# A change to a kernel

A Trainium2 kernel in raw Bass for eight cores. Each change is traced through the code before it is run; then its result is given, and at the end why.

## The inputs

From the reference program:

~~~python
kernel_name = 'mk_flamingo_gated_d2_seqx_r4_2a418d'
~~~

The reference program's inputs, by name, type and shape, before any split over the cores:

~~~text
x: float32 [8, 100, 256]
ctx_768: float32 [8, 361, 192]
mask_BxS2_bk0: bool [8, 361]
g_xattn: float32 [2]
g_ffn: float32 [2]
L0_xattn_Wq: float32 [256, 512]
L0_xattn_Wk: float32 [192, 512]
L0_xattn_Wv: float32 [192, 512]
L0_xattn_Wo: float32 [512, 256]
L0_xattn_bo: float32 [256]
L0_ffn_wf: float32 [256, 256]
L0_ffn_uf: float32 [256, 256]
L0_ffn_bf: float32 [256]
L0_ffn_wi: float32 [256, 256]
L0_ffn_ui: float32 [256, 256]
L0_ffn_bi: float32 [256]
L0_ffn_wc: float32 [256, 256]
L0_ffn_uc: float32 [256, 256]
L0_ffn_bc: float32 [256]
L0_ffn_wo: float32 [256, 256]
L0_ffn_uo: float32 [256, 256]
L0_ffn_bo: float32 [256]
L0_ffn_in_c: float32 [256]
L1_xattn_ln_x_g: float32 [192]
L1_xattn_ln_x_b: float32 [192]
L1_xattn_ln_l_g: float32 [256]
L1_xattn_ln_l_b: float32 [256]
L1_xattn_qn_g: float32 [64]
L1_xattn_kn_g: float32 [64]
L1_xattn_Wq: float32 [256, 256]
L1_xattn_Wkv: float32 [512, 192]
L1_xattn_Wlkv: float32 [512, 256]
L1_xattn_Wo: float32 [256, 256]
L1_xattn_bo: float32 [256]
L1_ffn_router_w: float32 [32, 256]
L1_ffn_router_bias: float32 [32]
L1_ffn_gate_w: float32 [32, 128, 256]
L1_ffn_up_w: float32 [32, 128, 256]
L1_ffn_down_w: float32 [32, 256, 128]
L1_ffn_sgate_w: float32 [512, 256]
L1_ffn_sup_w: float32 [512, 256]
L1_ffn_sdown_w: float32 [256, 512]
~~~

## The kernel

This version passes the check below. Parts that the changes do not touch are left out, as marked.

~~~python
import concourse.bass as bass
from concourse import mybir
from contextlib import ExitStack
NCORES = 8
NB = 8
S = 100
D = 256
KD = D // 128
C = 192
CR = C - 128
L = 361
LE = L + 1
LT = 3
LP = LT * 128
LR = L - 2 * 128
H0 = 8
H1 = 4
DH = 64
I0 = H0 * DH
I1 = H1 * DH
NK1 = LP + S
NE = 32
NSH = 4
GROUP = 4
NGROUPS = (NSH + NE) // GROUP
PART = GROUP * D
EARLY_GROUPS = 2
BIG = 1e30
HEADS0 = NB * H0
LNX_G, LNX_B, LNL_G, LNL_B, QN_G, KN_G, IN_C, BF, BI, BC = 0, 2, 4, 6, 8, 9, 10, 12, 14, 16
NCOLS = 18
WF_, WI_, WC_, OVER_CELL, WO_, UO_ = 0, 1, 2, 3, 6, 7
# ... lines 33 to 39 left out
        for n, (key, kind) in enumerate(seq):
# ... lines 41 to 48 left out
    def bank(self, key):
        return self.banks[self.at[key]]
    def done(self, key):
        return self.at[key] + 1
    def emptied(self, key):
        return self.count[key]
    def before(self, key):
        at = self.at[key]
        same = [n for n in range(at) if self.banks[n] is self.banks[at]]
        return self.left[same[-1]] if same else None
def build(nc, x, consts_in, ctx, ctx_t, mask, rows, w0, wo0, wffn, wlat, wctx, wo1, wrt, wmoe, ident_in, out):
    F = mybir.dt.float32
    R = mybir.dt.float32r
    BF16 = mybir.dt.bfloat16
    ALU = mybir.AluOpType
    ACT = mybir.ActivationFunctionType
    AX = mybir.AxisListType
    with ExitStack() as stack, ExitStack() as early, ExitStack() as late:
        def sb(name, shape, dt=F, where=stack):
            return where.enter_context(nc.sbuf_tensor(name, shape, dt))
        def sem(name):
            return stack.enter_context(nc.semaphore(name))
        ident = sb("ident", [128, 128])
        ROWS = 4 + NE
# ... lines 73 to 77 left out
        unit = sb("unit", [128, 1])
# ... lines 79 to 82 left out
        mask8 = sb("mask8", [1, L], mybir.dt.uint8)
        maskb = sb("maskb", [1, NK1], BF16)
        bob = sb("bob", [S, 2, D])
        X = sb("X", [S, NB, D])
# ... lines 87 to 90 left out
        MV = sb("MV", [S, 4, NB, 2])
        RS = sb("RS", [S, 4, NB])
        P = sb("P", [S, 3, 512])
# ... lines 94 to 99 left out
        WF = sb("WF", [128, 8, KD, D])
# ... lines 101 to 119 left out
        def chunks(ap, k):
            return ap.rearrange("p (k n) -> p k n", k=k)
        w_raw = [sb(f"w_raw{i}", [128, 3 * PART]) for i in range(EARLY_GROUPS)]
        HALF = KD * I0 // 2
        raw_k, raw_v, raw_q = (w_raw[0][:, i * KD * I0:(i + 1) * KD * I0] for i in range(3))
        def half_of(slot, i):
            return chunks(slot[:, i * HALF:(i + 1) * HALF], KD)
        def in_slot1(lo, n, k):
            return chunks(w_raw[1][:, lo:lo + n], k)
# ... lines 129 to 136 left out
        cT = sb("cT", [128, 2, 2, LE], F, early)
        cTs = [sb(n, [128, 2, 2, LE], R, early) for n in ("cTH", "cTL")]
# ... lines 139 to 169 left out
        hid = PTs
        late.close()
        bank = [stack.enter_context(nc.psum_tensor(f"bank{i}", [128, 512], F)) for i in range(8)]
        def part(g, p):
            return w_raw[g][:, p * PART:(p + 1) * PART]
        names = ["ld_x", "ld_xrest", "ld_small", "ld_wv", "ld_wo", "ld_ctok", "ld_l1", "ld_wf", "ld_mask", "stored",
                 "init",
                 "link",
                 "plink",
                 "tanh_g", "whi", "zeroed", "biased", "k_split", "q_split", "wv_split", "wo_split", "ct_split",
                 "st0", "rs0", "xn0", "st1", "rs1", "xn1",
                 "j1", "e1a", "e1v", "h1",
                 "scored", "maxed", "expd", "ptd", "pt_a", "pt_v", "pvd", "normed",
                 "celld", "own_x", "own_t",
                 "cst", "crs", "cnd", "kss", "knd", "mask_set",
                 "hx_done", "thd", "st2", "rs2", "z2d", "ztd", "zt_a", "zt_v", "qkd", "vd", "sqd", "qss", "rqd", "qknd",
                 "qktd", "qt_v", "kt_a", "v_a", "scored1", "maxed1", "expd1", "ptd1", "pt1_a", "pt1_v", "pvd1", "normed1",
                 "otd1", "ot_v", "ot_a", "wod1", "st3", "rs3", "y3d", "ytd", "yt_v", "yt_a",
                 "logd", "lsub", "lexp", "w_done",
                 "gate_d", "up_d", "sild", "hidd", "downd", "summed"]
        sems = {n: sem(n) for n in names}
        (ld_x, ld_xrest, ld_small, ld_wv, ld_wo, ld_ctok, ld_l1, ld_wf, ld_mask, stored, init, link, plink,
         tanh_g, whi, zeroed, biased, k_split, q_split, wv_split, wo_split, ct_split, st0, rs0, xn0, st1, rs1, xn1, j1, e1a, e1v, h1,
         scored, maxed, expd, ptd, pt_a, pt_v, pvd, normed, celld, own_x, own_t, cst, crs, cnd, kss, knd, mask_set,
         hx_done, thd, st2, rs2, z2d, ztd, zt_a, zt_v, qkd, vd, sqd, qss, rqd, qknd, qktd, qt_v, kt_a, v_a,
         scored1, maxed1, expd1, ptd1, pt1_a, pt1_v, pvd1, normed1, otd1, ot_v, ot_a, wod1, st3, rs3, y3d, ytd, yt_v, yt_a,
         logd, lsub, lexp, w_done, gate_d, up_d, sild, hidd, downd, summed) = (sems[n] for n in names)
        ld_ct = [sem("ld_ct0"), sem("ld_ct1")]
        ld_wk = [sem("ld_wk0"), sem("ld_wk1")]
        ld_wq = [sem("ld_wq0"), sem("ld_wq1")]
        ld_we = [sem(f"ld_we{g}") for g in range(NGROUPS)]
        def around0(p, place):
            b, c = divmod(p, H0 // 2)
            n = b + 1
            table = {(0, 0): [("v", b, 2), ("ot", b - 1)], (0, 1): [("k", b, 2), ("q", b, 1), ("gc", b - 2)],
                     (1, 0): [("xt", n), ("wo", b - 1)], (1, 1): [("k", b, 3), ("k", n, 0)],
                     (2, 0): [("v", n, 0), ("x1", b - 1)], (2, 1): [("q", n, 0), ("gf", b - 1)],
                     (3, 0): [("k", n, 1)], (3, 1): [("v", n, 1), ("gi", b - 1)]}
            keys = [key for key in table[c, place] if 0 <= key[1] < NB and (key[0] not in ("xt", "q") or key[1] % 2 == 0)]
            if place == 1 and c and b == 2:
                keys.append(("ct", c - 1))
            if place == 1 and b == NB - 1:
                keys += [[("kv", 0)], [("kv", 1), ("kv", 2)], [], []][c]
            return keys
        BEFORE0 = [("xt", 0), ("k", 0, 0), ("q", 0, 0)]
        FIRST0 = [("k", 0, 1), ("v", 0, 0), ("v", 0, 1)]
        AFTER0 = [("ot", NB - 1), ("gc", NB - 2), ("wo", NB - 1)] + [("kt", i) for i in range(LT)] + [(n, NB - 1) for n in ("x1", "gf", "gi", "gc")]
        def left_by(key):
            if key[0] == "v":
                return "dve" if key[2] == LT - 1 else "act"
            if key[0] in ("wo", "ct"):
                return "dve"
            return "act" if key[0] in ("x1", "gf", "gi", "gc", "kv", "kt") else "both"
        J1 = Jobs([bank[i] for i in (4, 5, 0, 1, 6)], [bank[1], bank[6], bank[0]], [bank[i] for i in (4, 5, 3)],
                  [(key, left_by(key)) for key in BEFORE0 + FIRST0 + [k for p in range(HEADS0 // 2) for i in range(2) for k in around0(p, i)] + AFTER0])
        SBANK = [bank[2], bank[3]]
        AHEAD = len(SBANK)
        SB1 = [bank[2], bank[3], bank[0], bank[1]]
        PB1 = [bank[4], bank[5], bank[6], bank[7]]
        ZT, OT, YT = [bank[3], bank[0]], [bank[3], bank[4]], [bank[1], bank[3]]
        GATE, UP, DOWN = [bank[4], bank[5]], [bank[6], bank[7]], [bank[0], bank[1], bank[2], bank[3]]
        SUMS = 1 + NE
        block = stack.enter_context(nc.Block())
        @block.sync
        def _(sp):
            def load_ct(b):
                s = b % 2
                if b >= 2:
                    sp.wait_ge(ct_split, b - 1)
                sp.dma_start(cT[:, s, :, :], chunks(ctx_t[b], KD)).then_inc(ld_ct[s], 16)
            def load_half(slot, g, i, done):
                sp.dma_start(slot[:, i * HALF:(i + 1) * HALF], w0[g, i]).then_inc(done[i], 16)
            def load_group(g):
                sp.dma_start(w_raw[g][:, :], wmoe[g, :, :]).then_inc(ld_we[g], 16)
# ... lines 244 to 257 left out
            sp.dma_start(X[:, 2:NB, :], chunks(x[:, 2 * D:NB * D], NB - 2)).then_inc(ld_xrest, 16)
            sp.wait_ge(k_split, 2)
            sp.dma_start(raw_k, wo0).then_inc(ld_wo, 16)
            sp.dma_start(WF[:, :, :, :], wffn.rearrange("p (g k n) -> p g k n", g=8, k=KD)).then_inc(ld_wf, 16)
# ... lines 262 to 265 left out
            sp.dma_start(Wrt[:, :, :], chunks(wrt, KD)).then_inc(ld_l1, 16)
            sp.dma_start(mask8[:, :], mask).then_inc(ld_mask, 16)
            load_ct(2)
            sp.wait_ge(q_split, 2)
            sp.wait_ge(wv_split, 1)
            sp.wait_ge(wo_split, 1)
            load_group(0)
            for b in range(3, NB):
                load_ct(b)
            sp.wait_ge(j1, J1.done(("kt", LT - 1)))
            load_group(1)
            sp.wait_ge(pvd, HEADS0)
            sp.wait_ge(j1, J1.done(("wo", NB - 1)))
            for g in range(EARLY_GROUPS, NGROUPS):
                load_group(g)
# ... lines 281 to 284 left out
        def _(pool):
            chain = [0]
            def own_result(ins):
                chain[0] += 1
                ins.then_inc(plink, 1)
                pool.wait_ge(plink, chain[0])
            def power(dst, src, width):
                return pool.tensor_tensor(dst, src, nhalf[0:dst.shape[0], 0:width], ALU.pow)
            pool.memset(nhalf[:, :], -0.5).then_inc(init, 1)
            pool.memset(unit[:, :], 1.0).then_inc(init, 1)
            pool.memset(onesb[:, :], 1.0).then_inc(init, 1)
            pool.memset(twos[:, :], 2.0).then_inc(init, 1)
            def split_ct(b):
                s = b % 2
                pool.wait_ge(ld_ct[s], 16 * (b // 2 + 1))
                pool.wait_ge(ct_split, b)
                if b >= 2:
                    pool.wait_ge(j1, J1.done(("k", b - 2, H0 // 2 - 1)))
                own_result(pool.tensor_tensor(cTs[0][:, s, :, :], cT[:, s, :, :], unit[:, 0:1].unsqueeze(2).broadcast_to([128, 2, LE]), ALU.mult))
                pool.tensor_tensor(cTs[1][:, s, :, :], cT[:, s, :, :], cTs[0][:, s, :, :].bitcast(F), ALU.subtract).then_inc(ct_split, 1)
            pool.wait_ge(init, 4)
            def power0(b):
                pool.wait_ge(st0, b + 1)
                power(RS[:, 0, b:b + 1], MV[:, 0, b, 1:2], 1).then_inc(rs0, 1)
            def power1(b):
                pool.wait_ge(st1, b + 1)
                power(RS[:, 1, b:b + 1], MV[:, 1, b, 1:2], 1).then_inc(rs1, 1)
            def choose(dst, src, b, done):
                width = src.shape[0]
                if b == 0:
                    pool.tensor_scalar(dst, src, ownb[0:width, 0:1], None, ALU.mult).then_inc(done, 1)
                else:
                    n = 1
# ... lines 318 to 322 left out
                    own_result(pool.tensor_scalar(part, src, ownb[0:width, b:b + 1], None, ALU.mult))
                    pool.wait_ge(done, b)
                    pool.tensor_tensor(dst, dst, part, ALU.add).then_inc(done, 1)
                    pool.wait_ge(done, b + 1)
            def choose_x(b):
                pool.wait_ge(e1v, J1.emptied(("wo", b))[1])
                choose(Xo[:, :], X[:, b, :], b, own_x)
            def choose_t(b):
                pool.wait_ge(e1a, J1.emptied(("x1", b))[1])
                choose(xT2o[:, :, :], xT2[:, b % 2, :, :], b, own_t)
            power0(0)
            power0(1)
            pool.wait_ge(whi, 3)
            pool.tensor_tensor(Wq0L[:, :, 0:256], half_of(raw_q, 0), W0H[:, 2, :, 0:256].bitcast(F), ALU.subtract).then_inc(q_split, 1)
            pool.wait_ge(whi, 4)
            src = chunks(raw_v, KD)
            own_result(pool.tensor_tensor(Wkv0L[:, 1, :], src[:, 0, :], W0H[:, 1, 0, :].bitcast(F), ALU.subtract))
            pool.tensor_tensor(W0H[CR:128, 1, 1, :], src[CR:128, 1, :], W0H[CR:128, 1, 1, :].bitcast(F), ALU.subtract).then_inc(wv_split, 1)
            pool.wait_ge(whi, 6)
            pool.tensor_tensor(Wq0L[:, :, 256:512], half_of(raw_q, 1), W0H[:, 2, :, 256:512].bitcast(F), ALU.subtract).then_inc(q_split, 1)
            split_ct(1)
            pool.wait_ge(ld_wo, 16)
            wide = raw_k
            halves = [t[:, :, :].rearrange("p k n -> p (k n)") for t in Wo0]
            own_result(pool.tensor_tensor(halves[0], wide, unit[:, 0:1].broadcast_to(list(wide.shape)), ALU.mult))
            pool.tensor_tensor(halves[1], wide, halves[0].bitcast(F), ALU.subtract).then_inc(wo_split, 1)
            pool.wait_ge(ld_small, 16 * 4)
            pool.wait_ge(ld_mask, 16)
            pool.memset(maskb[:, L:LP], -BIG).then_inc(mask_set, 1)
            pool.memset(maskb[:, LP:NK1], 0.0).then_inc(mask_set, 1)
            pool.tensor_scalar(maskb[:, 0:L], mask8[:, :], BIG, -BIG, ALU.mult, ALU.add).then_inc(mask_set, 1)
            for b in range(NB):
                ahead = b % 2 == 0 and b + 2 < NB
                if ahead:
                    power0(b + 2)
                if b:
                    power1(b - 1)
                if b == 1:
                    pool.wait_ge(cst, 1)
                    power(rstdc[:, :], mvc[:, :, 1], LT).then_inc(crs, 1)
                if b + 2 < NB:
                    split_ct(b + 2)
                if ahead:
                    power0(b + 3)
                if b:
                    choose_x(b - 1)
                    choose_t(b - 1)
                if b == NB - 1:
                    pool.wait_ge(kss, 1)
                    own_result(power(rk[:, :], ssk[:, :], LT * H1))
                    view = kraw.rearrange("p t (h d) -> p t h d", d=DH)
                    for i in range(LT):
                        pool.tensor_tensor(view[:, i, :, :], view[:, i, :, :],
                                           rk[:, i * H1:(i + 1) * H1].unsqueeze(2).broadcast_to([128, H1, DH]), ALU.mult).then_inc(knd, 1)
            power1(NB - 1)
            choose_x(NB - 1)
            choose_t(NB - 1)
# ... lines 380 to 386 left out
        def _(pe):
            E1 = {"act": e1a, "dve": e1v}
            def empty(key):
                before = J1.before(key)
                if before:
                    pe.wait_ge(E1[before[0]], before[1])
            def emptied(key):
                eng, n = J1.emptied(key)
                pe.wait_ge(E1[eng], n)
            def product(dst, w, v, start, stop):
                pe.matmul(dst, w[0], v[0], start=start, stop=False)
                pe.matmul(dst, w[0], v[1], start=False, stop=False)
                return pe.matmul(dst, w[1], v[0], start=False, stop=stop)
            def pt_wait(g):
                pe.wait_ge(pt_v if g % 2 else pt_a, g // 2 + 1)
            def turn(g):
                pe.wait_ge(expd, g + 1)
                if g >= 2:
                    pt_wait(g - 2)
                for i in range(LT):
                    m = pe.transpose(bank[4 + g % 2][:, i * S:(i + 1) * S], P[:, g % 3, i * 128:(i + 1) * 128], ident[0:S, 0:S])
                m.then_inc(ptd, 1)
            def values0(g):
                b, h = divmod(g, H0)
                if h == 0:
                    for i in range(LT):
                        emptied(("v", b, i))
                pt_wait(g)
                if h == 0 and b:
                    pe.wait_ge(normed, b)
                for i, k in enumerate((128, 128, LR)):
                    m = pe.matmul(bank[7][0:S, h * DH:(h + 1) * DH], PTs[0:k, g % 2, i * S:(i + 1) * S],
                                  v0[0:k, b % 2, i, h * DH:(h + 1) * DH], start=i == 0, stop=i == LT - 1)
                m.then_inc(pvd, 1)
# ... lines 421 to 436 left out
            def turn_rows(dst, src, n):
                for k in range(n):
                    m = pe.transpose(dst[:, k * S:(k + 1) * S], src[:, k * 128:(k + 1) * 128], ident[0:S, 0:S])
                return m
            def gates_of_cell(key):
                name, b = key
                g, dst = {"gf": WF_, "gi": WI_, "gc": WC_}[name], J1.bank(key)
                for i in range(KD):
                    for k in range(KD):
                        pe.matmul(dst[:, i * S:(i + 1) * S], WF[:, OVER_CELL + g, k, i * 128:(i + 1) * 128], cell2[:, b % 2, k, :],
                                  start=i == 0 and k == 0, stop=False)
            def gates_of_x(dst, b, g):
                for i in range(KD):
                    for k in range(KD):
                        m = pe.matmul(dst[:, i * S:(i + 1) * S], WF[:, g, k, i * 128:(i + 1) * 128], xT2[:, b % 2, k, :],
                                      start=False, stop=i == k == KD - 1)
                return m
            def gates(dst, b, g):
                if b == NB - 1:
                    return gates_of_x(dst, b, g)
                for i in range(KD):
                    part = dst[:, i * S:(i + 1) * S]
                    for k in range(KD):
                        pe.matmul(part, WF[:, g, k, i * 128:(i + 1) * 128], xT2[:, b % 2, k, :], start=k == 0, stop=False)
                    for k in range(KD):
                        m = pe.matmul(part, WF[:, OVER_CELL + g, k, i * 128:(i + 1) * 128], cell2[:, b % 2, k, :], start=False, stop=k == KD - 1)
                return m
            def beside(key):
# ... lines 465 to 467 left out
                if name == "xt":
                    if b == 0:
                        pe.wait_ge(ld_x, 32)
                    pe.wait_ge(xn0, b + 2)
                    for k in range(KD):
                        for i in range(2):
                            m = pe.transpose(dst[:, (k * 2 + i) * S:(k * 2 + i + 1) * S], XN0[:, i, k * 128:(k + 1) * 128], ident[0:S, 0:S])
                elif name == "x1":
                    pe.wait_ge(xn1, b + 1)
                    m = turn_rows(dst, XN1[:, b % 2, :], KD)
                elif name == "k":
                    c = key[2]
                    pe.wait_ge(ct_split, b + 1)
                    if b == 0:
                        pe.wait_ge(k_split, 1 + c // 2)
                    cols = slice(c * 128, (c + 1) * 128)
                    cH, cL = (t[:, b % 2, :, :] for t in cTs)
                    product(dst[:, 0:LE], [W0H[:, 0, 0, cols], Wkv0L[:, 0, cols]], [cH[:, 0, :], cL[:, 0, :]], True, False)
                    pe.matmul(dst[:, 0:LE], W0H[:, 0, 1, cols], cH[:, 1, :], start=False, stop=False)
                    m = pe.matmul(dst[:, 0:LE], W0H[:, 0, 1, cols], cL[:, 1, :], start=False, stop=True)
                elif name == "v":
                    i = key[2]
                    n = min(128, L - i * 128)
                    if b == 0:
                        pe.wait_ge(wv_split, 1)
                    cH, cL = (t[:, b % 2, :, i * 128:i * 128 + n] for t in cTs)
                    product(dst[0:n, :], [cH[:, 0, :], cL[:, 0, :]], [W0H[:, 1, 0, :], Wkv0L[:, 1, :]], True, False)
                    pe.matmul(dst[0:n, :], cH[:, 1, :], W0H[:, 1, 1, :], start=False, stop=False)
                    m = pe.matmul(dst[0:n, :], cL[:, 1, :], W0H[:, 1, 1, :], start=False, stop=True)
                elif name == "q":
                    if b == 0:
                        pe.wait_ge(q_split, 1 + key[2])
                    emptied(("xt", b))
                    for i in range(2):
                        c = key[2] * 2 + i
# ... lines 503 to 508 left out
                elif name == "wo":
                    if b == 0:
                        pe.wait_ge(wo_split, 1)
                    emptied(("ot", b))
                    for c in range(4):
# ... lines 514 to 539 left out
            def keep_busy(n):
                for i in range(n):
                    pe.matmul(bank[3][0:S, :], P[:, 0, 0:S], P[:, 1, :], start=True, stop=True)
# ... lines 543 to 565 left out
            def keep_warm(n, free):
                for i in range(n):
                    pe.matmul(free[0:S, :], ident[:, 0:S], WF[:, 0, :, :], start=True, stop=True)
# ... lines 569 to 588 left out
            def turn_to(dsts, src):
                for k, dst in enumerate(dsts):
                    m = pe.transpose(dst[:, 0:S], src[:, k * 128:(k + 1) * 128], ident[0:S, 0:S])
                return m
# ... lines 593 to 646 left out
            def gate_up(g):
                pe.wait_ge(ld_we[g], 16)
                for p, (dst, ready, left) in enumerate(((GATE[g % 2], gate_d, sild), (UP[g % 2], up_d, hidd))):
                    w = part(g, p)
                    if g >= 2:
                        pe.wait_ge(left, g - 1)
                    for e in range(GROUP):
                        for k in range(KD):
                            at = (k * GROUP + e) * 128
                            m = pe.matmul(dst[:, e * S:(e + 1) * S], w[:, at:at + 128], yT[:, k, :], start=k == 0, stop=k == KD - 1)
                    m.then_inc(ready, 1)
            def down(g):
                w = part(g, 2)
                pe.wait_ge(hidd, g + 1)
                for e in range(GROUP):
                    if g:
                        pe.wait_ge(summed, 1 if g == 1 else 1 + (g - 2) * GROUP + e + 1)
                    dst = DOWN[e if g else 0]
                    m = pe.matmul(dst[0:S, 0:D], hid[:, g % 2, e * S:(e + 1) * S], w[:, e * D:(e + 1) * D],
                                  start=g > 0 or e == 0, stop=g > 0 or e == GROUP - 1)
                    if g or e == GROUP - 1:
                        m.then_inc(downd, 1)
# ... lines 669 to 677 left out
        def _(act):
            def job(key):
                act.wait_ge(j1, J1.done(key))
            def copy(dst, src, scale=1.0):
                return act.activation(dst, src, ACT.Copy, scale=scale)
            def high(dst, src):
                act.activation(dst, src, ACT.Copy).then_inc(whi, 1)
            def high_half(g, slot, i, loaded):
                act.wait_ge(loaded[i], 16)
                high(W0H[:, g, :, i * 256:(i + 1) * 256], half_of(slot, i))
            act.wait_ge(ld_ct[0], 16)
            high(cTs[0][:, 0, :, :], cT[:, 0, :, :])
            high_half(0, raw_k, 0, ld_wk)
            high_half(2, raw_q, 0, ld_wq)
            def exps(g):
                act.wait_ge(maxed, g + 1)
                if g >= 3:
                    act.wait_ge(ptd, g - 2)
                act.activation(P[:, g % 3, 0:L], SBANK[g % AHEAD][0:S, 0:L], ACT.Exp, bias=nmax[:, g:g + 1],
                               accum_out=esum[:, g:g + 1]).then_inc(expd, 1)
            def turned(g):
                act.wait_ge(ptd, g + 1)
                if g >= 2:
                    act.wait_ge(pvd, g - 1)
                copy(PTs[:, g % 2, 0:LT * S], bank[4 + g % 2][:, 0:LT * S]).then_inc(pt_a, 1)
            def beside(key):
                name, b = key[0:2]
                s = b % 2
                src = J1.bank(key)
                if left_by(key) == "dve":
                    return
                job(key)
                if name == "xt":
                    copy(xnT0[0][:, :, :], chunks(src[:, 0:4 * S], KD)).then_inc(h1, 1)
                elif name == "x1":
                    if b >= 2:
                        act.wait_ge(own_t, b - 1)
                    copy(xT2[:, s, :, :], chunks(src[:, 0:KD * S], KD), 2.0).then_inc(e1a, 1)
                elif name == "k":
                    if key[2] == 0 and b >= 2:
                        act.wait_ge(scored, H0 * (b - 1))
                    copy(kT0[0][:, s, key[2], :], src[:, 0:LE]).then_inc(h1, 1)
                elif name == "v":
                    if key[2] == 0 and b >= 2:
                        act.wait_ge(pvd, H0 * (b - 1))
                    copy(v0[:, s, key[2], :], src[:, :]).then_inc(e1a, 1)
                elif name == "q":
                    i = key[2] * 2
                    copy(qT0[0][:, b // 2 % 2, i:i + 2, :], chunks(src[:, 0:4 * S], 2), DH ** -0.5).then_inc(h1, 1)
                elif name == "ot":
                    copy(oTh[:, s, :, :], chunks(src[:, 0:4 * S], 4)).then_inc(h1, 1)
                elif name == "gf":
                    if b == 0:
                        act.wait_ge(biased, 1)
                    for i in range(KD):
                        m = act.activation(gate_fi[:, i, :], src[:, i * S:(i + 1) * S], ACT.Tanh, bias=half_bias[:, i:i + 1], scale=0.25)
                    m.then_inc(e1a, 1)
                elif name == "gi":
                    for i in range(KD):
                        m = act.activation(gate_fi[:, KD + i, :], src[:, i * S:(i + 1) * S], ACT.Tanh, bias=half_bias[:, KD + i:KD + i + 1], scale=0.25)
                    m.then_inc(e1a, 1)
                elif name == "gc":
                    for i in range(KD):
                        m = act.activation(gate_c[:, i, :], src[:, i * S:(i + 1) * S], ACT.Tanh, bias=colv[:, BC + i:BC + i + 1], scale=0.5)
                    m.then_inc(e1a, 1)
                elif name == "kv":
                    copy(kraw[:, b, :], src[:, 0:I1])
                    act.activation(ksq[:, b, :], src[:, 0:I1], ACT.Square)
                    copy(V1[:, b, :], src[:, I1:2 * I1]).then_inc(e1a, 1)
                elif name == "kt":
                    copy(kT1[:, :, b * 128:(b + 1) * 128], chunks(src[:, 0:D], KD)).then_inc(e1a, 1)
            for key in BEFORE0:
                if key == ("q", 0, 0):
# ... lines 751 to 754 left out
            for g in range(AHEAD):
                exps(g)
            for key in FIRST0:
                beside(key)
            high_half(0, raw_k, 1, ld_wk)
            high_half(2, raw_q, 1, ld_wq)
            act.wait_ge(ld_small, 16 * 4)
            act.activation(gains[:, :], rowb[:, 0:4], ACT.Tanh).then_inc(tanh_g, 1)
            for p in range(HEADS0 // 2):
                turned(2 * p)
                for key in around0(p, 0):
                    beside(key)
                if p + 1 < HEADS0 // 2:
                    exps(2 * p + 2)
                    exps(2 * p + 3)
                for key in around0(p, 1):
                    beside(key)
            for key in AFTER0:
                beside(key)
            act.wait_ge(hx_done, 1)
            act.activation(th[:, :], bank[2][0:S, 0:D], ACT.Tanh, scale=0.5).then_inc(thd, 1)
            act.wait_ge(ztd, 1)
            act.activation(zT[:, 1, :], ZT[1][:, 0:S], ACT.Identity, bias=colv[:, LNL_B + 1:LNL_B + 2],
                           scale=colv[:, LNL_G + 1:LNL_G + 2]).then_inc(zt_a, 1)
            act.wait_ge(qkd, 1)
            act.activation(sqs, bank[4][0:S, :], ACT.Square).then_inc(sqd, 1)
            act.wait_ge(vd, 1)
            copy(V1[0:S, LT, :], bank[5][0:S, 0:I1]).then_inc(v_a, 1)
            act.wait_ge(qktd, 1)
            copy(kT1[:, :, LP:NK1], chunks(bank[7][:, 0:KD * S], KD)).then_inc(kt_a, 1)
            for h in range(H1):
                g = HEADS0 + h
                act.wait_ge(maxed1, h + 1)
                act.activation(P1[h][:, 0:NK1], SB1[h][0:S, 0:NK1], ACT.Exp, bias=nmax[:, g:g + 1], accum_out=esum[:, g:g + 1]).then_inc(expd1, 1)
            for h in (0, 2):
                act.wait_ge(ptd1, h + 1)
                copy(PT1[h], PB1[h][:, 0:4 * S]).then_inc(pt1_a, 1)
            act.wait_ge(otd1, 1)
            copy(o1T[:, 1, :], OT[1][:, 0:S]).then_inc(ot_a, 1)
            act.wait_ge(ytd, 1)
            copy(yT[:, 1, :], YT[1][:, 0:S]).then_inc(yt_a, 1)
            act.wait_ge(lsub, 1)
            act.activation(logit[:, :], logit[:, :], ACT.Exp).then_inc(lexp, 1)
            def gated(g):
                act.wait_ge(gate_d, g + 1)
                if g >= 2:
                    act.wait_ge(hidd, g - 1)
                act.activation(sil[:, g % 2, :], GATE[g % 2][:, 0:GROUP * S], ACT.Silu).then_inc(sild, 1)
# ... lines 803 to 805 left out
        def _(dve):
            chain = [0]
            def own_result(ins):
                chain[0] += 1
                ins.then_inc(link, 1)
                dve.wait_ge(link, chain[0])
            def job(key):
                dve.wait_ge(j1, J1.done(key))
            def stats(src, p, b, done):
                mv = MV[:, p, b, :]
                own_result(dve.bn_stats(bn[:, :], src))
                own_result(dve.bn_aggr(mv, bn[:, :]))
                if p == 2:
                    dve.tensor_scalar(mv[:, 1:2], mv[:, 1:2], 1.0 + 1e-5, 1e-10, ALU.mult, ALU.add).then_inc(done, 1)
                else:
                    dve.tensor_scalar(mv[:, 1:2], mv[:, 1:2], 1e-5, None, ALU.add).then_inc(done, 1)
            def standardise(dst, src, p, b):
                return dve.tensor_scalar(dst, src, MV[:, p, b, 0:1], RS[:, p, b:b + 1], ALU.subtract, ALU.mult)
            def low(key, dst, src, hi):
                dve.wait_ge(h1, J1.high[key])
                return dve.tensor_tensor(dst, src, hi.bitcast(F), ALU.subtract)
            def low_part(dst, src, hi, n, done):
                dve.wait_ge(whi, n)
                dve.tensor_tensor(dst, src, hi.bitcast(F), ALU.subtract).then_inc(done, 1)
            dve.memset(P[:, :, :], 0.0).then_inc(zeroed, 1)
            def low_half_k(i, n):
                cols = slice(i * 256, (i + 1) * 256)
                src = half_of(raw_k, i)
                dve.wait_ge(whi, n)
                dve.tensor_tensor(Wkv0L[:, 0, cols], src[:, 0, :], W0H[:, 0, 0, cols].bitcast(F), ALU.subtract)
                dve.tensor_tensor(W0H[CR:128, 0, 1, cols], src[CR:128, 1, :], W0H[CR:128, 0, 1, cols].bitcast(F), ALU.subtract).then_inc(k_split, 1)
            def low_half_q(i, n):
                cols = slice(i * 256, (i + 1) * 256)
                low_part(Wq0L[:, :, cols], half_of(raw_q, i), W0H[:, 2, :, cols], n, q_split)
            def put_bias(b):
                dve.wait_ge(xn0, b + 1)
                own_result(dve.tensor_tensor(X[:, b, :], X[:, b, :], bob[:, 0, :], ALU.add))
            def maximum(g):
                dve.wait_ge(scored, g + 1)
                dve.tensor_reduce(nmax[:, g:g + 1], SBANK[g % AHEAD][0:S, 0:L], AX.X, ALU.max, negate=True).then_inc(maxed, 1)
            def turned(g):
                dve.wait_ge(ptd, g + 1)
                if g >= 2:
                    dve.wait_ge(pvd, g - 1)
                dve.tensor_copy(PTs[:, g % 2, 0:LT * S], bank[4 + g % 2][:, 0:LT * S]).then_inc(pt_v, 1)
            def normalise(b):
                g0 = b * H0
                dve.wait_ge(expd, g0 + H0)
                own_result(dve.reciprocal(esum[:, g0:g0 + H0], esum[:, g0:g0 + H0]))
                dve.wait_ge(pvd, g0 + H0)
                dve.tensor_tensor(osb[:, b % 2, :].rearrange("p (h d) -> p h d", d=DH), bank[7][0:S, :].rearrange("p (h d) -> p h d", d=DH),
                                  esum[:, g0:g0 + H0].unsqueeze(2).broadcast_to([S, H0, DH]), ALU.mult).then_inc(normed, 1)
            def beside(key):
                name, b = key[0:2]
                s = b % 2
                src = J1.bank(key)
                if left_by(key) == "act":
                    return
                if name == "xt":
                    low(key, xnT0[1][:, :, :], chunks(src[:, 0:4 * S], KD), xnT0[0][:, :, :]).then_inc(e1v, 1)
                elif name == "k":
                    c = key[2]
                    low(key, kT0[1][:, s, c, :], src[:, 0:LE], kT0[0][:, s, c, :]).then_inc(e1v, 1)
                elif name == "v":
                    job(key)
                    dve.tensor_copy(v0[0:LR, s, LT - 1, :], src[0:LR, :]).then_inc(e1v, 1)
                elif name == "q":
                    i = key[2] * 2
                    dve.wait_ge(h1, J1.high[key])
                    dve.scalar_tensor_tensor(out=qT0[1][:, b // 2 % 2, i:i + 2, :].rearrange("p k n -> p (k n)"), in0=src[:, 0:4 * S],
                                             scalar=DH ** -0.5, in1=qT0[0][:, b // 2 % 2, i:i + 2, :].bitcast(F).rearrange("p k n -> p (k n)"),
                                             op0=ALU.mult, op1=ALU.subtract).then_inc(e1v, 1)
                elif name == "ot":
                    low(key, oTl[:, s, :, :], chunks(src[:, 0:4 * S], 4), oTh[:, s, :, :]).then_inc(e1v, 1)
                elif name == "wo":
                    job(key)
                    dve.scalar_tensor_tensor(out=X[:, b, :], in0=src[0:S, 0:D], scalar=gains[0:S, 0:1], in1=X[:, b, :],
                                             op0=ALU.mult, op1=ALU.add).then_inc(e1v, 1)
                    dve.wait_ge(e1v, J1.emptied(key)[1])
                elif name == "ct":
                    job(key)
                    for k, r in ((0, 128), (1, CR)):
                        m = dve.tensor_scalar(cval[0:r, k, b * 128:(b + 1) * 128], src[0:r, k * 128:(k + 1) * 128],
                                              colv[0:r, LNX_G + k:LNX_G + k + 1], colv[0:r, LNX_B + k:LNX_B + k + 1], ALU.mult, ALU.add)
                    m.then_inc(e1v, 1)
            def new_cell(t):
                s = t % 2
                dve.wait_ge(e1a, J1.emptied(("gc", t))[1])
                dve.wait_ge(celld, t + 1)
                dve.scalar_tensor_tensor(out=kept[:, :, :], in0=gate_fi[:, 0:KD, :], scalar=1.0, in1=cell2[:, s, :, :], op0=ALU.add, op1=ALU.mult)
                own_result(dve.scalar_tensor_tensor(out=entered[:, :, :], in0=gate_fi[:, KD:2 * KD, :], scalar=1.0, in1=gate_c[:, :, :],
                                                    op0=ALU.add, op1=ALU.mult))
                dve.scalar_tensor_tensor(out=cell2[:, 1 - s, :, :], in0=kept[:, :, :], scalar=0.5, in1=entered[:, :, :],
                                         op0=ALU.mult, op1=ALU.add).then_inc(celld, 1)
            def x1_norm(b):
                dve.wait_ge(rs1, b + 1)
                standardise(XN1[:, b % 2, :], X[:, b, :], 1, b).then_inc(xn1, 1)
            dve.wait_ge(ld_x, 32)
            for b in range(2):
                stats(X[:, b, :], 0, b, st0)
            for b in range(2):
                dve.wait_ge(rs0, b + 1)
                standardise(XN0[:, b, :], X[:, b, :], 0, b).then_inc(xn0, 1)
            low_part(cTs[1][:, 0, :, :], cT[:, 0, :, :], cTs[0][:, 0, :, :], 1, ct_split)
            low_half_k(0, 2)
            for key in BEFORE0:
                beside(key)
            for g in range(AHEAD):
                maximum(g)
            for key in FIRST0:
                beside(key)
            low_half_k(1, 5)
            for p in range(HEADS0 // 2):
                b, c = divmod(p, H0 // 2)
                ahead = b % 2 == 0 and b + 2 < NB
                turned(2 * p + 1)
                for key in around0(p, 0):
                    beside(key)
                if p + 1 < HEADS0 // 2:
                    maximum(2 * p + 2)
                    maximum(2 * p + 3)
                if c == 3:
                    normalise(b)
                if c == 1 and b:
                    stats(X[:, b - 1, :], 1, b - 1, st1)
                for key in around0(p, 1):
                    beside(key)
                if c == 1 and b == 0:
                    dve.wait_ge(tanh_g, 1)
                    dve.tensor_scalar(half_bias[:, :], colv[:, BF:BF + 4], 0.5, None, ALU.mult).then_inc(biased, 1)
                    dve.tensor_scalar(qk_gain[:, :], colv[:, QN_G:QN_G + 1], colv[:, KN_G:KN_G + 1], DH ** -0.5, ALU.mult, ALU.mult)
                    dve.tensor_scalar(cell2[:, 0, :, :], colv[:, IN_C:IN_C + KD].unsqueeze(2).broadcast_to([128, KD, S]), 2.0, None, ALU.mult).then_inc(celld, 1)
                    dve.tensor_scalar(bob[:, 1, :], bob[:, 1, :], gains[0:S, 1:2], None, ALU.mult)
                    own_result(dve.tensor_scalar(bob[:, 0, :], bob[:, 0, :], gains[0:S, 0:1], None, ALU.mult))
                if c == 2 and b == 0:
                    put_bias(0)
                    put_bias(1)
                if c == 0 and b == 1:
# ... lines 944 to 949 left out
                    own_result(m)
                    dve.tensor_scalar(mvc[:, :, 1], mvc[:, :, 1], 1e-5, None, ALU.add).then_inc(cst, 1)
                if c == 0 and b == 2:
                    dve.wait_ge(crs, 1)
                    for i in range(LT):
                        m = dve.tensor_scalar(ctok[:, i, :], ctok[:, i, :], mvc[:, i, 0:1], rstdc[:, i:i + 1], ALU.subtract, ALU.mult)
                    m.then_inc(cnd, 1)
                if c == 2 and b == NB - 1:
                    dve.wait_ge(e1a, J1.emptied(("kv", LT - 1))[1])
                    own_result(dve.tensor_reduce(ssk[:, :], ksq.rearrange("p t (h d) -> p t h d", d=DH), AX.X, ALU.add))
                    dve.tensor_scalar(ssk[:, :], ssk[:, :], 1.0 / DH, 1e-16, ALU.mult, ALU.max).then_inc(kss, 1)
                if c == 1 and b:
                    x1_norm(b - 1)
                if c == 1 and b >= 2:
                    new_cell(b - 2)
                if c in (0, 2) and ahead:
                    n = b + 2 + c // 2
                    dve.wait_ge(ld_xrest, 16)
                    stats(X[:, n, :], 0, n, st0)
                if c >= 2 and ahead:
                    n = b + c
                    dve.wait_ge(rs0, n + 1)
                    standardise(XN0[:, n % 2, :], X[:, n, :], 0, n).then_inc(xn0, 1)
                    put_bias(n)
            for key in AFTER0:
                if key == ("wo", NB - 1):
                    new_cell(NB - 2)
                if key == ("x1", NB - 1):
                    stats(X[:, NB - 1, :], 1, NB - 1, st1)
                    x1_norm(NB - 1)
                beside(key)
            new_cell(NB - 1)
            dve.wait_ge(own_x, NB)
            dve.wait_ge(thd, 1)
# ... lines 984 to 990 left out
            dve.wait_ge(ztd, 1)
            dve.tensor_scalar(zT[:, 0, :], ZT[0][:, 0:S], colv[:, LNL_G:LNL_G + 1], colv[:, LNL_B:LNL_B + 1], ALU.mult, ALU.add).then_inc(zt_v, 1)
            heads = dict(d=DH)
            dve.wait_ge(sqd, 1)
# ... lines 995 to 998 left out
            dve.tensor_tensor(qkn.rearrange("p (h d) -> p h d", **heads), bank[4][0:S, :].rearrange("p (h d) -> p h d", **heads),
                              rq[:, :].unsqueeze(2).broadcast_to([S, 2 * H1, DH]), ALU.mult).then_inc(qknd, 1)
            dve.wait_ge(qktd, 1)
            dve.tensor_scalar(qT1[:, :, :], chunks(bank[6][:, 0:KD * S], KD), qk_gain[:, 0:1], None, ALU.mult).then_inc(qt_v, 1)
            for h in range(H1):
                g = HEADS0 + h
                dve.wait_ge(scored1, h + 1)
                dve.tensor_reduce(nmax[:, g:g + 1], SB1[h][0:S, 0:NK1], AX.X, ALU.max, negate=True).then_inc(maxed1, 1)
            for h in (1, 3):
                dve.wait_ge(ptd1, h + 1)
# ... lines 1009 to 1023 left out
            def hidden(g):
                dve.wait_ge(sild, g + 1)
                dve.wait_ge(up_d, g + 1)
                if g >= 2:
                    dve.wait_ge(downd, 1 + (g - 2) * GROUP)
                dve.tensor_tensor(hid[:, g % 2, :], UP[g % 2][:, 0:GROUP * S], sil[:, g % 2, :], ALU.mult).then_inc(hidd, 1)
            def add_shared():
                dve.wait_ge(downd, 1)
                dve.scalar_tensor_tensor(out=Xo[:, :], in0=DOWN[0][0:S, 0:D], scalar=gains[0:S, 3:4], in1=Xo[:, :],
                                         op0=ALU.mult, op1=ALU.add).then_inc(summed, 1)
            def add_expert(r):
                dve.wait_ge(downd, 1 + r + 1)
                dve.wait_ge(summed, 1 + r)
                dve.scalar_tensor_tensor(out=Xo[:, :], in0=DOWN[r % GROUP][0:S, 0:D], scalar=w_tok[:, r:r + 1], in1=Xo[:, :],
                                         op0=ALU.mult, op1=ALU.add).then_inc(summed, 1)
# ... lines 1039 to 1065 left out
def kernel(**inputs):
# ... lines 1067 to 1070 left out
    def pad(v):
        return np.concatenate([v, np.zeros(128 * KD - v.shape[0], v.dtype)]).reshape(KD, 128)
    def twice(w):
        return np.concatenate([w, w[128:]])
    def by_group(w):
        return w.reshape(NGROUPS, GROUP, 128, KD, 128).transpose(0, 4, 3, 1, 2).reshape(NGROUPS, 128, PART)
# ... lines 1077 to 1080 left out
    cols = np.concatenate([pad(a["L1_xattn_ln_x_g"]), pad(a["L1_xattn_ln_x_b"]), pad(a["L1_xattn_ln_l_g"]), pad(a["L1_xattn_ln_l_b"]),
                           np.tile(a["L1_xattn_qn_g"], 2)[None], np.tile(a["L1_xattn_kn_g"], 2)[None], pad(a["L0_ffn_in_c"]),
                           pad(a["L0_ffn_bf"]), pad(a["L0_ffn_bi"]), pad(a["L0_ffn_bc"])])
    def by_partition(w):
        return w.reshape(-1, 128, w.shape[1]).transpose(1, 0, 2).reshape(128, -1)
    def halves(w):
        return np.stack([by_partition(w[:, i * 256:(i + 1) * 256]) for i in range(2)])
    def for_all(v):
        return np.repeat(v[None, :], 128, 0)
# ... lines 1090 to 1113 left out
    aps = {k[3:]: nc.dram_tensor(k, v.shape, mybir.dt.from_np(v.dtype), kind="ExternalInput").ap() for k, v in feeds[0].items()}
    out = nc.dram_tensor("out_0", (S, D), mybir.dt.float32, kind="ExternalOutput").ap()
# ... lines 1116 to 1119 left out
~~~

## The check

Each version is built for the chip and then run in the instruction-level simulator with its race detector on. The run must end, and the outputs must be finite and agree with the reference within bounds. A version can fail by a data race, a semaphore race, a deadlock, NaN or inf, wrong values, a read of memory that it has not written, or a refusal by the build. The simulator fills memory that was never written with NaN and refuses most reads of bytes that still belong to an earlier tile.

## Change 1, to the kernel above

~~~diff
--- before.py
+++ after.py
@@ -176,7 +176,7 @@
                  "init",
                  "link",
                  "plink",
-                 "tanh_g", "whi", "zeroed", "biased", "k_split", "q_split", "wv_split", "wo_split", "ct_split",
+                 "tanh_g", "whi", "zeroed", "biased", "k_split", "q_split", "wv_split", "wo_split", "ct_high", "ct_split",
                  "st0", "rs0", "xn0", "st1", "rs1", "xn1",
                  "j1", "e1a", "e1v", "h1",
                  "scored", "maxed", "expd", "ptd", "pt_a", "pt_v", "pvd", "normed",
@@ -189,7 +189,7 @@
                  "gate_d", "up_d", "sild", "hidd", "downd", "summed"]
         sems = {n: sem(n) for n in names}
         (ld_x, ld_xrest, ld_small, ld_wv, ld_wo, ld_ctok, ld_l1, ld_wf, ld_mask, stored, init, link, plink,
-         tanh_g, whi, zeroed, biased, k_split, q_split, wv_split, wo_split, ct_split, st0, rs0, xn0, st1, rs1, xn1, j1, e1a, e1v, h1,
+         tanh_g, whi, zeroed, biased, k_split, q_split, wv_split, wo_split, ct_high, ct_split, st0, rs0, xn0, st1, rs1, xn1, j1, e1a, e1v, h1,
          scored, maxed, expd, ptd, pt_a, pt_v, pvd, normed, celld, own_x, own_t, cst, crs, cnd, kss, knd, mask_set,
          hx_done, thd, st2, rs2, z2d, ztd, zt_a, zt_v, qkd, vd, sqd, qss, rqd, qknd, qktd, qt_v, kt_a, v_a,
          scored1, maxed1, expd1, ptd1, pt1_a, pt1_v, pvd1, normed1, otd1, ot_v, ot_a, wod1, st3, rs3, y3d, ytd, yt_v, yt_a,
@@ -201,11 +201,13 @@
         def around0(p, place):
             b, c = divmod(p, H0 // 2)
             n = b + 1
-            table = {(0, 0): [("v", b, 2), ("ot", b - 1)], (0, 1): [("k", b, 2), ("q", b, 1), ("gc", b - 2)],
-                     (1, 0): [("xt", n), ("wo", b - 1)], (1, 1): [("k", b, 3), ("k", n, 0)],
-                     (2, 0): [("v", n, 0), ("x1", b - 1)], (2, 1): [("q", n, 0), ("gf", b - 1)],
-                     (3, 0): [("k", n, 1)], (3, 1): [("v", n, 1), ("gi", b - 1)]}
-            keys = [key for key in table[c, place] if 0 <= key[1] < NB and (key[0] not in ("xt", "q") or key[1] % 2 == 0)]
+            first = [[("v", b, 2), ("ot", b - 1)], [("xt", n), ("wo", b - 1)], [("v", n, 0), ("x1", b - 1)], [("k", n, 1)]]
+            if b % 2 == 0:
+                second = [[("k", b, 2), ("q", b, 1)], [("k", b, 3), ("gc", b - 2)], [("k", n, 0), ("gf", b - 1)]]
+            else:
+                second = [[("k", b, 2), ("gc", b - 2)], [("k", b, 3), ("k", n, 0)], [("q", n, 0), ("gf", b - 1)]]
+            second.append([("v", n, 1), ("gi", b - 1)])
+            keys = [key for key in (second if place else first)[c] if 0 <= key[1] < NB and (key[0] not in ("xt", "q") or key[1] % 2 == 0)]
             if place == 1 and c and b == 2:
                 keys.append(("ct", c - 1))
             if place == 1 and b == NB - 1:
@@ -294,14 +296,11 @@
             pool.memset(unit[:, :], 1.0).then_inc(init, 1)
             pool.memset(onesb[:, :], 1.0).then_inc(init, 1)
             pool.memset(twos[:, :], 2.0).then_inc(init, 1)
-            def split_ct(b):
-                s = b % 2
-                pool.wait_ge(ld_ct[s], 16 * (b // 2 + 1))
-                pool.wait_ge(ct_split, b)
-                if b >= 2:
-                    pool.wait_ge(j1, J1.done(("k", b - 2, H0 // 2 - 1)))
-                own_result(pool.tensor_tensor(cTs[0][:, s, :, :], cT[:, s, :, :], unit[:, 0:1].unsqueeze(2).broadcast_to([128, 2, LE]), ALU.mult))
-                pool.tensor_tensor(cTs[1][:, s, :, :], cT[:, s, :, :], cTs[0][:, s, :, :].bitcast(F), ALU.subtract).then_inc(ct_split, 1)
+            def split_ct1():
+                pool.wait_ge(ld_ct[1], 16)
+                pool.wait_ge(ct_split, 1)
+                own_result(pool.tensor_tensor(cTs[0][:, 1, :, :], cT[:, 1, :, :], unit[:, 0:1].unsqueeze(2).broadcast_to([128, 2, LE]), ALU.mult))
+                pool.tensor_tensor(cTs[1][:, 1, :, :], cT[:, 1, :, :], cTs[0][:, 1, :, :].bitcast(F), ALU.subtract).then_inc(ct_split, 1)
             pool.wait_ge(init, 4)
             def power0(b):
                 pool.wait_ge(st0, b + 1)
@@ -340,33 +339,32 @@
             pool.tensor_tensor(W0H[CR:128, 1, 1, :], src[CR:128, 1, :], W0H[CR:128, 1, 1, :].bitcast(F), ALU.subtract).then_inc(wv_split, 1)
             pool.wait_ge(whi, 6)
             pool.tensor_tensor(Wq0L[:, :, 256:512], half_of(raw_q, 1), W0H[:, 2, :, 256:512].bitcast(F), ALU.subtract).then_inc(q_split, 1)
-            split_ct(1)
+            split_ct1()
             pool.wait_ge(ld_wo, 16)
             wide = raw_k
             halves = [t[:, :, :].rearrange("p k n -> p (k n)") for t in Wo0]
             own_result(pool.tensor_tensor(halves[0], wide, unit[:, 0:1].broadcast_to(list(wide.shape)), ALU.mult))
             pool.tensor_tensor(halves[1], wide, halves[0].bitcast(F), ALU.subtract).then_inc(wo_split, 1)
             pool.wait_ge(ld_small, 16 * 4)
-            pool.wait_ge(ld_mask, 16)
-            pool.memset(maskb[:, L:LP], -BIG).then_inc(mask_set, 1)
-            pool.memset(maskb[:, LP:NK1], 0.0).then_inc(mask_set, 1)
-            pool.tensor_scalar(maskb[:, 0:L], mask8[:, :], BIG, -BIG, ALU.mult, ALU.add).then_inc(mask_set, 1)
             for b in range(NB):
                 ahead = b % 2 == 0 and b + 2 < NB
+                if b:
+                    power1(b - 1)
                 if ahead:
                     power0(b + 2)
-                if b:
-                    power1(b - 1)
                 if b == 1:
                     pool.wait_ge(cst, 1)
                     power(rstdc[:, :], mvc[:, :, 1], LT).then_inc(crs, 1)
-                if b + 2 < NB:
-                    split_ct(b + 2)
                 if ahead:
                     power0(b + 3)
                 if b:
                     choose_x(b - 1)
                     choose_t(b - 1)
+                if b == 2:
+                    pool.wait_ge(ld_mask, 16)
+                    pool.memset(maskb[:, L:LP], -BIG).then_inc(mask_set, 1)
+                    pool.memset(maskb[:, LP:NK1], 0.0).then_inc(mask_set, 1)
+                    pool.tensor_scalar(maskb[:, 0:L], mask8[:, :], BIG, -BIG, ALU.mult, ALU.add).then_inc(mask_set, 1)
                 if b == NB - 1:
                     pool.wait_ge(kss, 1)
                     own_result(power(rk[:, :], ssk[:, :], LT * H1))
@@ -685,6 +683,11 @@
             def high_half(g, slot, i, loaded):
                 act.wait_ge(loaded[i], 16)
                 high(W0H[:, g, :, i * 256:(i + 1) * 256], half_of(slot, i))
+            def high_ct(b):
+                s = b % 2
+                act.wait_ge(ld_ct[s], 16 * (b // 2 + 1))
+                act.wait_ge(j1, J1.done(("k", b - 2, H0 // 2 - 1)))
+                copy(cTs[0][:, s, :, :], cT[:, s, :, :]).then_inc(ct_high, 1)
             act.wait_ge(ld_ct[0], 16)
             high(cTs[0][:, 0, :, :], cT[:, 0, :, :])
             high_half(0, raw_k, 0, ld_wk)
@@ -761,6 +764,7 @@
             act.wait_ge(ld_small, 16 * 4)
             act.activation(gains[:, :], rowb[:, 0:4], ACT.Tanh).then_inc(tanh_g, 1)
             for p in range(HEADS0 // 2):
+                b, c = divmod(p, H0 // 2)
                 turned(2 * p)
                 for key in around0(p, 0):
                     beside(key)
@@ -769,6 +773,8 @@
                     exps(2 * p + 3)
                 for key in around0(p, 1):
                     beside(key)
+                if c == 2 and b + 2 < NB:
+                    high_ct(b + 2)
             for key in AFTER0:
                 beside(key)
             act.wait_ge(hx_done, 1)
@@ -837,6 +843,11 @@
             def low_half_q(i, n):
                 cols = slice(i * 256, (i + 1) * 256)
                 low_part(Wq0L[:, :, cols], half_of(raw_q, i), W0H[:, 2, :, cols], n, q_split)
+            def low_ct(b):
+                s = b % 2
+                dve.wait_ge(ct_high, b - 1)
+                dve.wait_ge(ct_split, b)
+                dve.tensor_tensor(cTs[1][:, s, :, :], cT[:, s, :, :], cTs[0][:, s, :, :].bitcast(F), ALU.subtract).then_inc(ct_split, 1)
             def put_bias(b):
                 dve.wait_ge(xn0, b + 1)
                 own_result(dve.tensor_tensor(X[:, b, :], X[:, b, :], bob[:, 0, :], ALU.add))
@@ -919,6 +930,8 @@
                 b, c = divmod(p, H0 // 2)
                 ahead = b % 2 == 0 and b + 2 < NB
                 turned(2 * p + 1)
+                if c == 2 and b >= 2:
+                    new_cell(b - 2)
                 for key in around0(p, 0):
                     beside(key)
                 if p + 1 < HEADS0 // 2:
@@ -928,8 +941,10 @@
                     normalise(b)
                 if c == 1 and b:
                     stats(X[:, b - 1, :], 1, b - 1, st1)
-                for key in around0(p, 1):
+                for i, key in enumerate(around0(p, 1)):
                     beside(key)
+                    if c == 1 and b and i == 0:
+                        x1_norm(b - 1)
                 if c == 1 and b == 0:
                     dve.wait_ge(tanh_g, 1)
                     dve.tensor_scalar(half_bias[:, :], colv[:, BF:BF + 4], 0.5, None, ALU.mult).then_inc(biased, 1)
@@ -958,12 +973,8 @@
                     dve.wait_ge(e1a, J1.emptied(("kv", LT - 1))[1])
                     own_result(dve.tensor_reduce(ssk[:, :], ksq.rearrange("p t (h d) -> p t h d", d=DH), AX.X, ALU.add))
                     dve.tensor_scalar(ssk[:, :], ssk[:, :], 1.0 / DH, 1e-16, ALU.mult, ALU.max).then_inc(kss, 1)
-                if c == 1 and b:
-                    x1_norm(b - 1)
-                if c == 1 and b >= 2:
-                    new_cell(b - 2)
-                if c in (0, 2) and ahead:
-                    n = b + 2 + c // 2
+                if c in (1, 2) and ahead:
+                    n = b + 1 + c
                     dve.wait_ge(ld_xrest, 16)
                     stats(X[:, n, :], 0, n, st0)
                 if c >= 2 and ahead:
@@ -971,6 +982,8 @@
                     dve.wait_ge(rs0, n + 1)
                     standardise(XN0[:, n % 2, :], X[:, n, :], 0, n).then_inc(xn0, 1)
                     put_bias(n)
+                if c == 3 and b + 2 < NB:
+                    low_ct(b + 2)
             for key in AFTER0:
                 if key == ("wo", NB - 1):
                     new_cell(NB - 2)
~~~

### Trace

1. Hunks in diff order.
 - Names and unpacking: a new semaphore `ct_high`, placed at the same position in both lists.
 - `around0`: even b now has its own order. `("k", n, 0)` moves from (1,1) to (2,1), `("gc", b-2)` moves to (1,1), and the empty-for-even `q` of n goes. Odd b keeps its order.
 - Pool: `split_ct(b)` shrinks to `split_ct1()`. The calls for b+2 go, with their waits on `ld_ct`, `ct_split` and `j1`. `power1` goes ahead of `power0`, and the mask writes move to b == 2.
 - ACT: `high_ct(b+2)` at the end of c == 2 writes `cTs[0]` and increments `ct_high`.
 - DVE: `low_ct(b+2)` at the end of c == 3 writes `cTs[1]` and increments `ct_split`. `new_cell(b-2)` moves to the start of c == 2, `x1_norm(b-1)` goes behind the first key of (1,1), and the `stats` of row b+2 move to c == 1, while those of row b+3 stay at c == 2.

2. Does the new split keep its counts? `high_ct(2)` waits for `ld_ct[0]` at 16*(1+1) = 32, the second load of slot 0, and takes `ct_high` to 1. `low_ct(2)` waits for `ct_high` >= 1 and `ct_split` >= 2, then makes 3. The first two increments are DVE's low part of context 0 and Pool's `split_ct1`, which waits for `ct_split` >= 1. Middle trip: `high_ct(4)` makes `ct_high` 3, and `low_ct(4)` waits for 3 and 4. Last: `high_ct(7)` makes 6, and `low_ct(7)` waits for 6 and 7, then makes 8. The chain is ordered, and each wait names one set of increments.

3. Can `high_ct(b+2)` overwrite a slot still being read? It waits for `J1.done(("k", b, 3))`, in (1,1). The `v` jobs of b end with `("v", b, 2)` in (0,0), earlier in `j1`. The Trainium skill's TensorE page says matmuls start and complete in program order, so that count covers those reads. `low_ct` inherits it through `ct_high`. The reload of `cT` for b waits for `ct_split` >= b-1, reached after the low part of b-2, which itself follows the high part. This closes.

4. Is there a cycle through the load? `load_ct(4)` needs `ct_split` 3, given at b = 0, c = 3, and `high_ct(4)` stands at b = 2, c = 2. `load_ct(3)` follows `load_group(0)`, whose waits are on `q_split`, `wv_split` and `wo_split`, all in Pool's prologue. `high_ct(3)` stands at b = 1, c = 2. No cycle shows here.

5. Are the operands legal? `high_ct` is an ACT Copy between SBUF tensors, and `low_ct` a DVE subtraction between SBUF tensors that all start at partition 0. Context 0 already uses both forms. No new space is taken.

6. Pool order: at even b, `power1(b-1)` waits for `st1` from the `stats` at c == 1, and `power0(b+2)` for the `st0` that DVE issues later in the same c. DVE's `x1_norm(b-1)` needs only `power1`, now first. With the old order it would have waited behind an `st0` not yet issued, so the swap is needed and suffices. At b = 0, `power0(2)` and `power0(3)` meet `stats` at c = 1 and c = 2, and `standardise` for row 2 at c = 2 waits for `rs0` >= 3. That closes. The mask writes at b == 2 still have `ld_mask` ahead of them.

7. `new_cell(b-2)` at c == 2 needs `gc` of b-2. That job is in (1,1) for even b and (0,1) for odd b, both earlier. `gf` of b-1 comes in (2,1), later, and reads the cell that `new_cell` makes. PE's wait on `celld` for it is in left-out lines, so it is not judged.

8. Who orders PE's reads of `cTs`? The `k` branch has `pe.wait_ge(ct_split, b + 1)`. The `v` branch has only `if b == 0: pe.wait_ge(wv_split, 1)` and then reads `cTs[...][:, b % 2, ...]`. So a `v` job depends on an earlier `k` job of its context in the same queue.

9. Before the change, `("k", n, 0)` in (1,1) preceded `("v", n, 0)` in (2,0), so the wait for n+1 came first. After it, even b has `("v", n, 0)` in (2,0) and `("k", n, 0)` in (2,1). At b = 0, n = 1, the sequence is k(0,2), q(0,1), k(0,3), then v(1,0), then k(1,0). The highest `ct_split` count PE has waited for before v(1,0) is 1. Its read of slot 1 of both `cTs` tensors needs count 2.

10. Does another path order Pool's `split_ct1` before v(1,0)? PE's `q_split` >= 2 for q(0,1) is met by the Pool instruction just ahead of `split_ct1()`, so it proves nothing about the split. Pool signals after the split are `wo_split`, first met by PE at `("wo", 0)` in b = 1, and `rs0` of 3, which DVE first waits for at the tail of b = 0, c = 2, after the `beside` keys of that trip. DVE's `low_ct(2)` waits for `ct_split` 2 at c = 3. ACT waits for `whi`-side loads, `init`, `j1`, `ptd`, `pvd`, `maxed` and `ld_small`, none following the split. The bank waits of `empty` go to ACT and DVE, which have learnt nothing of it by then. The first lines of PE's `beside` are left out; the printed waits give no order.

11. Middle trip, b = 2, n = 3: `low_ct(3)` ran on DVE at the tail of b = 1, and PE then waits on later DVE results such as `pt_v`, in the in-order DVE queue, before v(3,0). The skill's PSUM page gives VectorE a strict FIFO, which makes this later case much weaker as a fault. At b = 4 and b = 6 it is alike. The last even trip, b = 6, has n = 7, split at b = 5. The exposed trip is b = 0, where the writer is Pool.

12. Consequence at b = 0: PE's stationary reads of `cTs[:, 1, :, 0:128]` for v(1,0) run against Pool's two writes with nothing between them. On a fast PE they would take unwritten bytes; on a slow one the values are right. The race itself does not depend on which happens.

13. Forecast: no deadlock showed in the traced waits, and the new ACT and DVE split is well ordered. The fault is that v(1,0) lost its leading `k` job and with it the `ct_split` wait. An unordered write and read of SBUF is expected to be reported first, with a read of unwritten bytes only if the timing is unfavourable.

Verdict before the run: it fails with a data race (chance of passing: 5 in 100).

### Result

The version failed with a data race.

~~~text
RaceCondition: Single-core race (core 0)
READ(cTH) without proper synchronization with prior op WRITE(cTH) which is Pool instruction #16, but this READ is only synchronized with Pool instructions through #15.
Prior Instruction I-127 :  PL TensorTensor wait:S[ct_split]>=1 out=[dt.float32r@cTH_set+724:[[1448, 128], [1, 724]]] in=[dt.float32@cT_set+724:[[1448, 128], [1, 724]], dt.float32@unit_set:[[1, 128], [0, 2], [0, 362]]] op=AluOpType.mult  update:S[plink]++1
Current Instruction I-441 :  PE Matmult wait:S[e1v]>=6 out=[dt.float32@bank0_set:[[512, 128], [1, 512]]] in=[dt.float32r@W0H_set+1024:[[3072, 128], [1, 512]], dt.float32r@cTH_set+724:[[1448, 128], [1, 128]]] start_tensor_calc=True stop_tensor_calc=False tile_size=(128, 128) tile_position=(0, 0) 
~~~

## Trying a fix

Steps 8 to 10 found this fault. Current instruction I-441 reads `cTH_set+724`, slot 1, for `("v", 1, 0)`, and I-127 is Pool's write in `split_ct1`. The `v` branch on PE must wait for `ct_split` itself, so that job order no longer matters.

~~~diff
--- before.py
+++ after.py
@@ -489,4 +489,5 @@
                     if b == 0:
                         pe.wait_ge(wv_split, 1)
+                    pe.wait_ge(ct_split, b + 1)
                     cH, cL = (t[:, b % 2, :, i * 128:i * 128 + n] for t in cTs)
                     product(dst[0:n, :], [cH[:, 0, :], cL[:, 0, :]], [W0H[:, 1, 0, :], Wkv0L[:, 1, :]], True, False)
~~~

For v(1,0) the wait asks for `ct_split` 2, which Pool gives after both writes of slot 1 without needing that job. For later contexts `low_ct` ran at c == 3 of the trip before the one that holds the job, so no cycle follows. Each `low_ct` increment is ordered after the counts waited for, so the count does not race. A second fault in the moved norms, or in PE's left-out lines, remains the main risk; none shows in the printed waits. Chance of passing: 88 in 100.

The patched version passed the check.

The run confirms the missing order: with the wait in the `v` branch the patched version passed, though it was not run on a chip. The patch cures the fault and keeps the new job order. The wait holds back only v(1,0). For the other `v` jobs the count was already given ahead of something PE had waited for, so it adds no order there. The wait need not stand in the `v` branch: a wait on PE for `ct_split` 2 directly ahead of v(1,0) would give this order.

## Why change 1 failed

Before the change, the `k` job of the next context stood ahead of its first `v` job in PE's queue, and its `pe.wait_ge(ct_split, b + 1)` covered both. The `v` branch had no wait of its own on the split.

The rule, from the Trainium skill's architecture overview: engines run in parallel, and only a semaphore orders one behind another. A chip has the same gap and could read unsplit bytes; that was not run.

The trace in hindsight. The forecast was right. Step 9 decided it, and step 10 closed the other paths; both hold.

Steps 7 and 10 rested partly on left-out lines of PE's `beside`. The message confirms that those held no wait covering v(1,0). Step 7's open question on `celld` is settled for the simulator: the patched version passes with `new_cell` at its new place. Step 11's view of b = 2, 4 and 6 fits the code: DVE's later `pt_v` counts follow `low_ct`. The read of unwritten bytes that step 13 names as possible is not shown by the run: the race was reported.

To carry over. When jobs on a queue are reordered, list which job carries the wait for each shared buffer. Check on every trip, the first included, that each reader of that buffer still comes after that job or after another wait that covers the write.
